# A change to a kernel

A Trainium2 kernel in raw Bass. Each change is traced through the code before it is run; then its result is given, and at the end why.

## The kernel

This version passes the check below. Parts that the changes do not touch are left out, as marked.

~~~python
from contextlib import ExitStack
import numpy as np
import concourse.bass as bass
from concourse import mybir
F32 = mybir.dt.float32
BF16 = mybir.dt.bfloat16
I32 = mybir.dt.int32
ALU = mybir.AluOpType
ACT = mybir.ActivationFunctionType
AX_X = mybir.AxisListType.X
P = 128
D = 128
BATCH, SEQ = 32, 64
TILES = BATCH * SEQ // P
CTX_D = 96
HEADS, HEAD_D = 16, 64
INNER = HEADS * HEAD_D
PAIRS = HEADS // 2
XHEADS, XHEAD_D = 4, 32
EXPERTS, HIDDEN = 16, 512
CAP = BATCH * SEQ // EXPERTS
SLOTS = EXPERTS * CAP
DEPTH = 6
WINDOW = 32
FF = D * 4 * 2 // 3
FF_CHUNKS = 3
GROUP = 4
LN_EPS = 1e-5
NORM_FLOOR = 1e-24
LN_SHIFT = 17
MASKED = -1e30
C_IDENT, C_SHIFT, C_TRI, C_ONES, C_MASK = 0, 128, 256, 384, 512
C_ROPE, C_EXPERT, C_END = 576, 832, 848
# ... lines 34 to 36 left out
    def __init__(self, sem, value):
        self.sem, self.value = sem, value
class Queue:
    def __init__(self, counts):
        self.steps, self.waited, self.counts = [], {}, counts
    def wait(self, *marks):
        for m in marks:
            if isinstance(m, (list, tuple)):
                self.wait(*m)
            elif m is not None and self.waited.get(m.sem, 0) < m.value:
                self.waited[m.sem] = m.value
                self.steps.append((None, m.sem, m.value))
    def do(self, instruction, sem=None, by=1):
        self.steps.append((instruction, sem, by))
        if sem is None:
            return None
        self.counts[sem] = self.counts.get(sem, 0) + by
        return Mark(sem, self.counts[sem])
    def play(self, engine, sems):
        for instruction, sem, value in self.steps:
            if instruction is None:
                engine.wait_ge(sems[sem], value)
            elif sem is None:
                instruction(engine)
            else:
                instruction(engine).then_inc(sems[sem], value)
class Ring:
    def __init__(self, buffers):
        self.buffers, self.free, self.turn = buffers, [[] for _ in buffers], -1
    def take(self):
        self.turn = (self.turn + 1) % len(self.buffers)
        free, self.free[self.turn] = self.free[self.turn], None
        assert free is not None, "a buffer is taken before its last use is written down"
        return self.turn, self.buffers[self.turn], free
    def done(self, n, *marks):
        self.free[n] = list(marks)
def build(nc, t, out):
    counts = {}
    pe, act, dve, pool, sp = (Queue(counts) for _ in range(5))
    ctx = ExitStack()
    with ctx:
        def sb(name, shape, dt=F32):
            return ctx.enter_context(nc.sbuf_tensor(name, shape, dt))
        x = sb("x", [P, TILES, D])
        x_in = sb("x_in", [P, TILES, D])
        ctx_t = sb("ctx_t", [CTX_D, BATCH * SEQ])
        const = sb("const", [P, C_END])
        cols = sb("cols", [P, B_END])
        rows = sb("rows", [1, R_END])
        scales = sb("scales", [P, 2, DEPTH, HEAD_D])
        rope = sb("rope", [P, DEPTH, 4, HEAD_D])
        ff_bias = sb("ff_bias", [P, DEPTH, D])
        tri_b = sb("tri_b", [P, P], BF16)
        ones_b = sb("ones_b", [P, P], BF16)
        w_in = [sb(f"w_in{n}", [P, 3 * INNER]) for n in range(2)]
        w_out = [sb(f"w_out{n}", [P, PAIRS, D]) for n in range(2)]
        w_ff1 = [sb(f"w_ff1{n}", [P, 2 * FF_CHUNKS, P]) for n in range(2)]
        w_ff2 = [sb(f"w_ff2{n}", [P, FF_CHUNKS, D]) for n in range(2)]
        wx = sb("wx", [P, 4, D])
        wg = sb("wg", [D, EXPERTS])
        def ring(name, n, shape, dt=F32):
            return Ring([sb(f"{name}{i}", shape, dt) for i in range(n)])
        r_stat = ring("stat", 8, [P, 12])
        r_xn = ring("xn", 4, [P, D])
        r_xt = ring("xt", 5, [P, P])
        r_raw = ring("raw", 2, [P, INNER])
        r_sq = ring("sq", 2, [P, INNER])
        r_cos = ring("cos", 4, [P, INNER])
        r_sin = ring("sin", 2, [P, INNER])
        r_norm = ring("norm", 2, [P, 3, 2, HEADS])
        wide_rings = {
            "q": ring("qt", 1, [P, PAIRS, P]), "k": ring("kt", 1, [P, PAIRS, P]), "v": ring("v", 4, [P, INNER]),
            "p": ring("p", 2, [P, INNER]), "pt": ring("pt", 1, [P, INNER]), "ot": ring("ot", 1, [P, PAIRS, P])}
        narrow_rings = {
            "q": ring("xqt", 2, [P, 1, P]), "k": ring("xkt", 2, [P, 1, P]), "v": ring("xv", 3, [P, D]),
            "p": ring("xp", 2, [P, 2 * P]), "pt": ring("xpt", 1, [P, 2 * P]), "ot": ring("xot", 1, [P, 1, P])}
        rings_of = {"A": wide_rings, "L": wide_rings, "X": narrow_rings}
        r_soft = ring("soft", 5, [P, 3 * HEADS])
        r_ffx = ring("ffx", 1, [P, GROUP * P])
        r_gate = ring("gate", 2, [P, GROUP * P])
        r_hid = ring("hid", 1, [P, FF_CHUNKS, GROUP * P])
        r_big = Ring([ctx.enter_context(nc.psum_tensor(f"big{i}", [P, 1024], F32)) for i in range(3)])
        r_small = Ring([ctx.enter_context(nc.psum_tensor(f"small{i}", [P, 512], F32)) for i in range(2)])
        ident = const[:, C_IDENT:C_IDENT + P]
        shift = const[:, C_SHIFT:C_SHIFT + P]
        ones_row = const[0:1, C_ONES:C_ONES + P]
        m_const = sp.do(lambda e: e.dma_start(const[:, :], t["const"]), "const_loaded", 16)
        x_loaded = []
        x_d = t["x"].rearrange("(t p) d -> p t d", p=P)
        for q in range(4):
            a, b = 4 * q, 4 * q + 4
            x_loaded += 4 * [sp.do(lambda e, a=a, b=b: e.dma_start(x[:, a:b, :], x_d[:, a:b, :]),
                                   f"x_loaded{q}", 16)]
        for n, name in enumerate(("wq", "wk", "wv")):
            k = D if n == 0 else CTX_D
            m_wa = sp.do(lambda e, n=n, k=k, name=name: e.dma_start(
                w_in[1][0:k, n * INNER:(n + 1) * INNER], t[name]), "first_weights", 16)
        m_wa = sp.do(lambda e: e.dma_start(
            w_out[1][:, :, :], t["wo"].rearrange("(j p) n -> p j n", p=P)), "first_weights", 16)
        m_ctx = sp.do(lambda e: e.dma_start(ctx_t[:, :], t["ctx_t"]), "context_loaded", 16)
        for dst, src in ((cols[:, :], t["cols"]), (rows[:, :], t["rows"]), (wx[:, :, :], t["wx"]),
                         (wg[:, :], t["wg"]), (scales[:, :, :, :], t["scales"].to_broadcast([P, 2, DEPTH, HEAD_D])),
                         (ff_bias[:, :, :], t["ff_bias"].to_broadcast([P, DEPTH, D]))):
            m_param = sp.do(lambda e, dst=dst, src=src: e.dma_start(dst, src), "parameters_loaded", 16)
        layer_free = [[], []]
        layer_loaded = {}
        def load_layer(n):
            b = n % 2
            sp.wait(layer_free[b])
            sem = f"layer_weights{b}"
            sp.do(lambda e: e.dma_start(w_in[b][:, :], t["wqkv"][n]), sem, 16)
            sp.do(lambda e: e.dma_start(w_out[b][:, :, :], t["lwo"][n].rearrange("(j p) n -> p j n", p=P)), sem, 16)
            sp.do(lambda e: e.dma_start(w_ff1[b][:, :, :], t["ff1"][n]), sem, 16)
            layer_loaded[n] = sp.do(lambda e: e.dma_start(
                w_ff2[b][:, :, :], t["ff2"][n].rearrange("(c p) n -> p c n", p=P)), sem, 16)
        load_layer(0)
        dve.wait(m_const)
        for dst, at, n in ((tri_b, C_TRI, P), (ones_b, C_ONES, P)):
            m_bf = dve.do(lambda e, dst=dst, at=at, n=n: e.tensor_copy(dst[:, :], const[:, at:at + n]), "bf16_constants")
        pool.wait(m_const, m_param)
        for n in range(DEPTH):
            for s in range(2):
                base = const[:, C_ROPE + 2 * s * HEAD_D:C_ROPE + 2 * (s + 1) * HEAD_D]
                m_rope = pool.do(lambda e, n=n, s=s, base=base: e.tensor_tensor(
                    rope[:, n, 2 * s, :], base[:, 0:HEAD_D], scales[:, s, n, :], ALU.mult), "rope_tables")
                half = HEAD_D // 2
                for h in range(2):
                    m_rope = pool.do(lambda e, n=n, s=s, base=base, h=h: e.tensor_tensor(
                        rope[:, n, 2 * s + 1, h * half:(h + 1) * half],
                        base[:, HEAD_D + h * half:HEAD_D + (h + 1) * half],
                        scales[:, s, n, (1 - h) * half:(2 - h) * half], ALU.mult), "rope_tables")
        x_ready = list(x_loaded)
        x_read = [[] for _ in range(TILES)]
        exp_tables = lambda: act.do(lambda e: e.preload_act_table_set("natural_log_exp_and_others"))
        exp_tables()
        def norm_factors(src, mark):
            sn, st, sfree = r_stat.take()
            dve.wait(mark, sfree)
            m = dve.do(lambda e: e.bn_stats(st[:, 0:6], src), "norm_stats")
            dve.wait(m)
            m = dve.do(lambda e: e.bn_aggr(st[:, 6:8], st[:, 0:6]), "norm_stats")
            act.wait(m)
            m = act.do(lambda e: e.activation(st[:, 8:9], st[:, 7:8], ACT.Ln, bias=st[:, 9:10]), "log")
            act.wait(m)
            m = act.do(lambda e: e.activation(st[:, 8:9], st[:, 8:9], ACT.Exp, scale=-0.5), "inverse_root")
            return sn, st, m
        def layer_norm(src, factors, place=None):
            sn, st, m = factors
            n, xn, free = r_xn.take() if place is None else (None, None, None)
            dve.wait(m, free)
            dst = xn[:, :] if place is None else place
            m = dve.do(lambda e: e.tensor_scalar(dst, src, st[:, 6:7], st[:, 8:9], ALU.subtract, ALU.mult),
                       "normalized")
            r_stat.done(sn, m)
            return n, xn, m
# ... lines 192 to 197 left out
        def transposed(src, mark):
            ps_n, ps, ps_free = r_small.take()
            pe.wait(mark, ps_free, m_const)
            m_read = pe.do(lambda e: e.transpose(ps[:, 0:P], src, ident), "tile_turned")
            n, xt, free = r_xt.take()
            act.wait(m_read, free)
            m = act.do(lambda e: e.activation(xt[:, :], ps[:, 0:P], ACT.Copy), "tile_copied")
            r_small.done(ps_n, m)
            return n, xt, m, m_read
        def evacuate(ps_n, ps, width, ring_to, mark, sem):
            n, dst, free = ring_to.take()
            flat = dst[:, :] if len(dst.shape) == 2 else dst[:, :, :].rearrange("p a b -> p (a b)")
            act.wait(mark, free)
            m = act.do(lambda e: e.activation(flat[:, 0:width], ps[:, 0:width], ACT.Copy), sem)
            r_big.done(ps_n, m)
            return n, dst, m
        def input_factors(s):
            i = s["tile"]
            s["factors"] = norm_factors(x[:, i, :], x_ready[i])
        def input_turn(s):
            n, xn, m = layer_norm(x[:, s["tile"], :], s["factors"])
            s["xt_n"], s["xt"], s["xt_m"], m_read = transposed(xn[:, :], m)
            r_xn.done(n, m_read)
        def input_layer(s):
            i = s["tile"]
            ps_n, ps, ps_free = r_small.take()
            pe.wait(x_ready[i], ps_free)
            pe.do(lambda e: e.matmul(ps[0:64, 0:P], x[:, i, 0:64], ident, start=True, stop=True))
            m = pe.do(lambda e: e.matmul(ps[64:128, 0:P], x[:, i, 64:128], shift, start=True, stop=True),
                      "shifted")
            x_read[i] = [m]
            n, xt, free = r_xt.take()
            act.wait(m, free)
            m = act.do(lambda e: e.activation(xt[:, :], ps[:, 0:P], ACT.Copy), "tile_copied")
            r_small.done(ps_n, m)
            s["xt_n"], s["xt"], s["xt_m"] = n, xt, m
        def project_cross(s, which):
            i, first = s["tile"], s["kind"] == "A"
            n_out = PAIRS if first else 1
            ps_n, ps, free = r_big.take()
            pe.wait(free, s["xt_m"], m_ctx, m_wa if first else m_param)
            if which == "q":
                rhs, k = s["xt"][:, :], D
            else:
                rhs, k = ctx_t[:, i * P:(i + 1) * P], CTX_D
            off = 0 if which == "q" else INNER
            for j in range(n_out):
                lhs = w_in[1][0:k, off + j * P:off + (j + 1) * P] if first else wx[0:k, 0 if which == "q" else 1, :]
                m = pe.do(lambda e, j=j, lhs=lhs: e.matmul(ps[:, j * P:(j + 1) * P], lhs, rhs, start=True, stop=True),
                          "cross_projected" if j == n_out - 1 else None)
            if which == "q":
                r_xt.done(s["xt_n"], m)
            s[which + "_n"], s[which], s[which + "_m"] = evacuate(
                ps_n, ps, n_out * P, rings_of[s["kind"]][which], m, which + "_ready")
        def project_cross_v(s):
            i, first = s["tile"], s["kind"] == "A"
            ps_n, ps, free = r_big.take()
            pe.wait(free, m_ctx, m_wa if first else m_param)
            lhs = ctx_t[:, i * P:(i + 1) * P]
            if first:
                for c in range(2):
                    m = pe.do(lambda e, c=c: e.matmul(ps[:, c * 512:(c + 1) * 512], lhs,
                                                      w_in[1][0:CTX_D, 2 * INNER + c * 512:2 * INNER + (c + 1) * 512],
                                                      start=True, stop=True), "v_projected" if c else None)
            else:
                m = pe.do(lambda e: e.matmul(ps[:, 0:D], lhs, wx[0:CTX_D, 2, :], start=True, stop=True), "v_projected")
            s["v_n"], s["v"], s["v_m"] = evacuate(ps_n, ps, INNER if first else D, rings_of[s["kind"]]["v"], m, "v_ready")
        def project_layer(s, which):
            b, col = s["layer"] % 2, {"q": 0, "k": 1, "v": 2}[which]
            ps_n, ps, free = r_big.take()
            pe.wait(free, s["xt_m"], layer_loaded[s["layer"]])
            for c in range(2):
                at = col * INNER + c * 512
                m = pe.do(lambda e, c=c, at=at: e.matmul(ps[:, c * 512:(c + 1) * 512], s["xt"][:, :],
                                                         w_in[b][:, at:at + 512], start=True, stop=True),
                          "rows_projected" if c else None)
            if which == "v":
                r_xt.done(s["xt_n"], m)
                s["v_n"], s["v"], s["v_m"] = evacuate(ps_n, ps, INNER, wide_rings["v"], m, "v_ready")
                return
            s[which + "_raw"] = evacuate(ps_n, ps, INNER, r_raw, m, "rows_raw")
        def rotate(s, which):
            col = "qk".index(which)
# ... lines 281 to 297 left out
        def square(s, which):
            raw_n, raw, raw_m, m_sin = s[which + "_raw"]
            sq_n, sq, sq_free = r_sq.take()
            act.wait(raw_m, sq_free)
            m = act.do(lambda e: e.activation(sq[:, :], raw[:, :], ACT.Square), "squared")
            r_raw.done(raw_n, m_sin, m)
            s[which + "_sq"] = (sq_n, sq, m)
        def sum_squares(s, which):
            sq_n, sq, m_sq = s[which + "_sq"]
            col = "qk".index(which)
            if col == 0:
                s["norm"] = r_norm.take()
            nm, n_free = s["norm"][1:]
            dve.wait(n_free, m_sq)
            s["norm_m"] = dve.do(lambda e: e.tensor_reduce(
                nm[:, 0, col, :], sq[:, :].rearrange("p (h d) -> p h d", d=HEAD_D), AX_X, ALU.add), "norm_summed")
            r_sq.done(sq_n, s["norm_m"])
        def inverse_norms(s):
            nm, m = s["norm"][1], s["norm_m"]
            dve.wait(m)
            m = dve.do(lambda e: e.tensor_scalar(nm[:, 0, :, :], nm[:, 0, :, :], NORM_FLOOR, None, ALU.max),
                       "norm_summed")
            act.wait(m)
            m = act.do(lambda e: e.activation(nm[:, 1, :, :], nm[:, 0, :, :], ACT.Ln, scale=2.0 ** LN_SHIFT), "log")
            act.wait(m)
            s["norm_m"] = act.do(lambda e: e.activation(nm[:, 2, :, :], nm[:, 1, :, :], ACT.Exp,
                                                        bias=floor_shift[:, :], scale=-0.5), "inverse_root")
        def scale_rows(s, which):
            c_n, cs, m_add = s[which + "_rows"]
            n_n, nm, _ = s["norm"]
            col = "qk".index(which)
            heads = lambda ap: ap.rearrange("p (h d) -> p h d", d=HEAD_D)
            pool.wait(m_add, s["norm_m"])
            m = pool.do(lambda e: e.tensor_tensor(
                heads(cs[:, :]), heads(cs[:, :]),
                nm[:, 2, col, :, None].to_broadcast([P, HEADS, HEAD_D]), ALU.mult), "rows_ready")
            if col == 1:
                r_norm.done(n_n, m)
            s[which + "_rows"][2] = m
        def turn(s, which):
            c_n, cs, m_rows = s[which + "_rows"]
            ps_n, ps, free = r_big.take()
            pe.wait(free, m_rows)
            for j in range(PAIRS):
                m = pe.do(lambda e, j=j: e.transpose(ps[:, j * P:(j + 1) * P], cs[:, j * P:(j + 1) * P], ident),
                          "rows_turned" if j == PAIRS - 1 else None)
            r_cos.done(c_n, m)
            s[which + "_n"], s[which], s[which + "_m"] = evacuate(
                ps_n, ps, INNER, wide_rings[which], m, which + "_ready")
        def scores(s):
            wide = s["kind"] != "X"
            pairs, hd = (PAIRS, HEAD_D) if wide else (XHEADS // 2, XHEAD_D)
            width, groups = pairs * P, pairs * 2
            masked = s["kind"] == "L"
            rings = rings_of[s["kind"]]
            step = P if wide else 512
            ps_n, ps, free = r_big.take()
            pe.wait(free, s["q_m"], s["k_m"])
            qt, kt = s["q"], s["k"]
            for n in range(pairs):
                for b in range(2):
                    for h in range(2):
                        j = (n + h * (pairs // 2)) % pairs if wide else n
                        if wide:
                            lo, jj = h * hd, j
                        else:
                            lo, jj = (2 * j + h) * hd, 0
                        last = n == pairs - 1 and b == 1 and h == 1
                        m = pe.do(lambda e, j=j, b=b, h=h, lo=lo, jj=jj: e.matmul(
                            ps[h * 64:h * 64 + 64, j * step + b * SEQ:j * step + (b + 1) * SEQ],
                            qt[lo:lo + hd, jj, b * SEQ:(b + 1) * SEQ], kt[lo:lo + hd, jj, b * SEQ:(b + 1) * SEQ],
                            start=True, stop=True), "scored" if last else None)
            rings["q"].done(s["q_n"], m)
            rings["k"].done(s["k_n"], m)
            scale = {"A": HEAD_D ** -0.5, "X": XHEAD_D ** -0.5, "L": 8.0}[s["kind"]]
            grouped = lambda ap: ap[:, 0:width].rearrange("p (g k) -> p g k", k=SEQ)
            p_n, p, p_free = rings["p"].take()
            t_n, sm, t_free = r_soft.take()
            score = ps[:, :].rearrange("p (j c) -> p j c", c=step)[:, 0:pairs, 0:P].rearrange(
                "p j (b k) -> p j b k", k=SEQ)
            by_pair = lambda ap: ap.rearrange("p (j b) -> p j b", b=2)
            dve.wait(m, t_free, p_free)
            if masked:
                out = p[:, 0:width].rearrange("p (j b k) -> p j b k", b=2, k=SEQ)
                m = dve.do(lambda e, score=score: e.tensor_tensor(
                    out, score, const[:, None, None, C_MASK:C_MASK + SEQ].to_broadcast([P, pairs, 2, SEQ]), ALU.add),
                    "masked")
                r_big.done(ps_n, m)
                score = out
                dve.wait(m)
            m = dve.do(lambda e: e.tensor_reduce(by_pair(sm[:, 0:groups]), score, AX_X, ALU.max), "row_max")
            dve.wait(m)
            m = dve.do(lambda e: e.tensor_tensor(
                p[:, 0:width].rearrange("p (j b k) -> p j b k", b=2, k=SEQ), score,
                by_pair(sm[:, 0:groups])[:, :, :, None].to_broadcast([P, pairs, 2, SEQ]), ALU.subtract),
                "max_subtracted")
            if not masked:
                r_big.done(ps_n, m)
            s["soft"] = (p_n, p, t_n, sm, m, width, groups, scale)
        def exponentials(s):
            p_n, p, t_n, sm, m, width, groups, scale = s["soft"]
            act.wait(m)
            s["exp_m"] = act.do(lambda e: e.activation(p[:, 0:width], p[:, 0:width], ACT.Exp, scale=scale),
                                "exponentials")
# ... lines 402 to 415 left out
        def turn_probabilities(s):
            p_n, p, width = s["soft"][0], s["soft"][1], s["soft"][5]
            rings = rings_of[s["kind"]]
            ps_n, ps, free = r_big.take()
            pe.wait(free, s["p_m"])
            for j in range(width // P):
                m = pe.do(lambda e, j=j: e.transpose(ps[:, j * P:(j + 1) * P], p[:, j * P:(j + 1) * P], ident),
                          "probabilities_turned" if j == width // P - 1 else None)
            rings["p"].done(p_n, m)
            s["pt_n"], s["pt"], s["pt_m"] = evacuate(ps_n, ps, width, rings["pt"], m, "pt_ready")
        def weigh(s):
            wide = s["kind"] != "X"
            pairs, hd = (PAIRS, HEAD_D) if wide else (XHEADS // 2, XHEAD_D)
            pt, v = s["pt"], s["v"]
            ps_n, ps, free = r_big.take()
            pe.wait(free, s["pt_m"], s["v_m"])
            for n in range(pairs):
                for h in range(2):
                    for b in range(2):
                        j = n
                        head = 2 * j + h
                        lo, at = (h * hd, b * 512 + j * SEQ) if wide else (head * hd, b * 512)
                        last = n == pairs - 1 and h == 1 and b == 1
                        m = pe.do(lambda e, j=j, b=b, h=h, head=head, lo=lo, at=at: e.matmul(
                            ps[lo:lo + hd, at:at + SEQ],
                            v[b * SEQ:(b + 1) * SEQ, head * hd:(head + 1) * hd],
                            pt[b * SEQ:(b + 1) * SEQ, j * P + h * SEQ:j * P + (h + 1) * SEQ],
                            start=True, stop=True), "weighed" if last else None)
            rings = rings_of[s["kind"]]
            rings["pt"].done(s["pt_n"], m)
            rings["v"].done(s["v_n"], m)
            n_out = PAIRS if wide else 1
            s["o_n"], o, free = rings["ot"].take()
            s["o"] = o
            act.wait(m, free)
            s["o_m"] = act.do(lambda e: e.activation(
                o[:, 0:n_out, :].rearrange("p j (b q) -> p b j q", q=SEQ), ps[:, :].rearrange("p (b j q) -> p b j q", b=2, q=SEQ)[:, :, 0:n_out, :], ACT.Copy),
                "heads_ready")
            r_big.done(ps_n, s["o_m"])
        def output(s):
            i, kind = s["tile"], s["kind"]
            o = s["o"]
            ps_n, ps, free = r_small.take()
            pe.wait(free, s["o_m"], m_const, m_param)
            if kind != "L":
                at = R_BO0 if kind == "A" else R_BO1
                pe.do(lambda e: e.matmul(ps[:, 0:D], ones_row, rows[:, at:at + D], start=True, stop=False))
            n_in = 1 if kind == "X" else PAIRS
            for j in range(n_in):
                w = {"A": lambda j: w_out[1][:, j, :], "X": lambda j: wx[:, 3, :],
                     "L": lambda j: w_out[s["layer"] % 2][:, j, :]}[kind](j)
                m = pe.do(lambda e, j=j, w=w: e.matmul(ps[:, 0:D], o[:, j, :], w, start=(j == 0 and kind == "L"),
                                                       stop=(j == n_in - 1)), "output_projected" if j == n_in - 1 else None)
            rings_of[kind]["ot"].done(s["o_n"], m)
            dve.wait(m, x_read[i], x_ready[i])
            x_ready[i] = dve.do(lambda e: e.tensor_tensor(x[:, i, :], x[:, i, :], ps[:, 0:D], ALU.add), "x_updated")
            r_small.done(ps_n, x_ready[i])
            if kind == "X":
                dve.wait(x_ready[i])
                s["kept"] = dve.do(lambda e: e.tensor_copy(x_in[:, i, :], x[:, i, :]), "x_kept")
                s["factors"] = norm_factors(x[:, i, :], x_ready[i])
            s["done"] = m
        def enter_layers(s):
            i = s["tile"]
            dve.wait(s["kept"])
            x_ready[i] = layer_norm(x[:, i, :], s["factors"], place=x[:, i, :])[2]
        def ff_input(s):
            i = s["tile"]
            ps_n, ps, free = r_small.take()
            pe.wait(x_ready[i], free)
# ... lines 486 to 491 left out
            r_small.done(ps_n, m1)
            pool.wait(m2, x_read[i], m_param)
            s["biased"] = pool.do(lambda e: e.tensor_tensor(
                x[:, i, :], x[:, i, :], ff_bias[:, s["layer"], :], ALU.add), "bias_added")
            s["xs"] = (n, xs, norm_factors(xs[:, :], m2))
        def ff_norm(s):
            n, xs, factors = s["xs"]
            xn_n, xn, m = layer_norm(xs[:, :], factors)
            r_xs.done(n, m)
            s["xn"] = (xn_n, xn, m)
        def ff_turn(s):
# ... lines 503 to 508 left out
            if k == 0:
                g["fx_n"], g["fx"], g["fx_free"] = r_ffx.take()
            act.wait(m, g["fx_free"], m_param)
            fx = g["fx"]
            g["fx_m"] = act.do(lambda e: e.activation(
# ... lines 514 to 516 left out
        def ff_hidden(s):
# ... lines 518 to 543 left out
            r_ffx.done(g["fx_n"], m)
        def ff_output(s):
            layer, i, g = s["layer"], s["tile"], s["group"]
            k, hid = i % GROUP, g["h"]
# ... lines 548 to 556 left out
            if k == GROUP - 1:
                r_hid.done(g["h_n"], m)
            if i == TILES - 1 and layer + 2 < DEPTH:
                layer_free[layer % 2] = [m]
                load_layer(layer + 2)
            if layer == DEPTH - 1:
                pool.wait(x_ready[i])
                m = pool.do(lambda e: e.tensor_tensor(x_in[:, i, :], x_in[:, i, :], x[:, i, :], ALU.add),
                            "result_ready")
                sp.wait(m)
                s["stored"] = sp.do(lambda e: e.dma_start(out[i * P:(i + 1) * P, :], x_in[:, i, :]), "stored", 16)
        r_xs = ring("xs", 2, [P, D])
        logits = sb("logits", [P, TILES, EXPERTS])
        work = ring("route_work", 2, [P, EXPERTS])
        onehot_b = sb("onehot_b", [P, TILES, EXPERTS], BF16)
        chosen_b = sb("chosen_b", [P, TILES, EXPERTS], BF16)
        top = sb("top", [P, 8, TILES])
        slot = sb("slot", [P, 2, TILES], I32)
        r_b2 = ring("moe_b2", 4, [1, D])
        zeros_n, zeros_buf, _ = r_hid.take()
        zeros = zeros_buf[:, 0:2, :].rearrange("p a b -> p (a b)")
        dispatched = t["dispatched"]
        answers = t["answers"]
        m_z = pool.do(lambda e: e.memset(zeros, 0.0), "zeros")
        sp.wait(m_z)
        d_v = dispatched.rearrange("(h p s) d -> h p (s d)", h=2, p=P)
        for h in range(2):
            m_clear = sp.do(lambda e, h=h: e.dma_start(d_v[h], zeros), "dispatch_cleared", 16)
        m_zero_row = sp.do(lambda e: e.dma_start(answers[SLOTS:SLOTS + 1, :], zeros_buf[0:1, 0, 0:D]), "zero_row", 16)
        r_hid.done(zeros_n, m_clear, m_zero_row)
        expert_w = {}
        def load_expert(e_id):
            n1, both, free1 = r_cos.take()
            n2, b2, free2 = r_b2.take()
            w1, w2 = both[:, 0:HIDDEN], both[:, HIDDEN:].rearrange("p (c d) -> p c d", d=D)
            sp.wait(free1, free2)
            sem = f"expert_weights{n1}"
            sp.do(lambda e: e.dma_start(w1, t["mw1"][e_id]), sem, 16)
            sp.do(lambda e: e.dma_start(b2[:, :], t["mb2"][e_id:e_id + 1, :]), sem, 16)
            m = sp.do(lambda e: e.dma_start(w2, t["mw2"][e_id].rearrange("(c p) d -> p c d", p=P)), sem, 16)
            expert_w[e_id] = (n1, w1, w2, n2, b2, m)
        for e_id in range(4):
            load_expert(e_id)
        def route_factors(s):
            i = s["tile"]
            s["factors"] = norm_factors(x[:, i, :], x_ready[i])
        def route_turn(s):
            i = s["tile"]
            s["kept"] = layer_norm(x[:, i, :], s["factors"], place=x_in[:, i, :])[2]
            s["rt_n"], s["rt"], s["rt_m"], _ = transposed(x_in[:, i, :], s["kept"])
        def route_logits(s):
            i = s["tile"]
            ps_n, ps, free = r_small.take()
            pe.wait(s["rt_m"], free, m_param)
            pe.do(lambda e: e.matmul(ps[:, 0:EXPERTS], s["rt"][:, :], wg[:, :], start=True, stop=False))
            m = pe.do(lambda e: e.matmul(ps[:, 0:EXPERTS], ones_row, rows[:, R_BG:R_BG + EXPERTS],
                                         start=False, stop=True), "logits_ready")
            r_xt.done(s["rt_n"], m)
            dve.wait(m)
            s["logits"] = dve.do(lambda e: e.tensor_copy(logits[:, i, :], ps[:, 0:EXPERTS]), "logits_copied")
            r_small.done(ps_n, s["logits"])
        def chain(fn, *marks):
            dve.wait(*marks)
            m = dve.do(fn, "routing")
            dve.wait(m)
            return m
# ... lines 623 to 637 left out
        def route_count(s):
            i = s["tile"]
            s["count_n"], ps, free = r_small.take()
            s["count"] = ps
            pe.wait(s["choice"], free, m_bf)
            pe.do(lambda e: e.matmul(ps[:, 0:EXPERTS], tri_b[:, :], onehot_b[:, i, :], start=True, stop=False))
            s["count_m"] = pe.do(lambda e: e.matmul(ps[:, 0:EXPERTS], ones_b[:, :], chosen_b[:, i, :],
                                                    start=False, stop=True), "earlier_counted")
# ... lines 646 to 667 left out
        dve.wait(m_chosen)
        def gates(tiles):
            whole = [P, TILES, EXPERTS]
            m = chain(lambda e: e.tensor_tensor(logits[:, :, :], logits[:, :, :],
                                                top[:, 0, :, None].to_broadcast(whole), ALU.subtract))
            act.wait(m)
            m = act.do(lambda e: e.activation(logits[:, :, :], logits[:, :, :], ACT.Exp), "gate_exponentials")
            chain(lambda e: e.tensor_reduce(top[:, 1, :], logits[:, :, :], AX_X, ALU.add), m)
            chain(lambda e: e.reciprocal(top[:, 2, :], top[:, 1, :]))
        QUARTER = EXPERTS // 4
        tokens, replies = [], []
        by_expert = lambda ap: ap.rearrange("(e p) d -> p e d", p=P)
        def load_tokens(tiles):
            sp.wait(tiles[-1]["dispatched"])
            for h in range(2):
                tokens.append(r_raw.take())
                replies.append(r_sin.take())
                for q in range(2):
                    first = (2 * h + q) * QUARTER
                    sp.wait(tokens[h][2])
                    m = sp.do(lambda e, h=h, q=q, first=first: e.dma_start(
                        tokens[h][1][:, q * QUARTER * D:(q + 1) * QUARTER * D].rearrange("p (e d) -> p e d", d=D),
                        by_expert(dispatched[first * CAP:(first + QUARTER) * CAP, :])), f"tokens_loaded{2 * h + q}", 16)
                    for s in experts[first:first + QUARTER]:
                        s["tokens_m"] = m
        def expert_turn(s):
            h, k = divmod(s["expert"], EXPERTS // 2)
            n, buf, _ = tokens[h]
            s["xt_n"], s["xt"], s["xt_m"], m = transposed(buf[:, k * D:(k + 1) * D], s["tokens_m"])
            if k == EXPERTS // 2 - 1:
                r_raw.done(n, m)
        def expert_hidden(s):
            w1, xt = expert_w[s["expert"]][1], s["xt"]
            ps_n, ps, free = r_big.take()
            pe.wait(free, s["xt_m"], expert_w[s["expert"]][5])
            for c in range(HIDDEN // P):
                m = pe.do(lambda e, c=c: e.matmul(
                    ps[:, c * P:(c + 1) * P], w1[:, c * P:(c + 1) * P], xt[:, :], start=True, stop=True),
                    "expert_hidden" if c == HIDDEN // P - 1 else None)
            r_xt.done(s["xt_n"], m)
            s["h_n"], hb, h_free = r_sq.take()
            s["h"] = hb
            act.wait(m, h_free, m_param)
            for c in range(HIDDEN // P):
                at = B_MOE1 + s["expert"] * (HIDDEN // P) + c
                m = act.do(lambda e, c=c, at=at: e.activation(
                    hb[:, c * P:(c + 1) * P], ps[:, c * P:(c + 1) * P], ACT.Relu, bias=cols[:, at:at + 1]),
                    "expert_relu")
            r_big.done(ps_n, m)
            s["h_m"] = m
        def expert_output(s):
            n1, _, w2, n2, b2, _ = expert_w[s["expert"]]
            hb = s["h"]
            ps_n, ps, free = r_small.take()
            pe.wait(free, s["h_m"])
            pe.do(lambda e: e.matmul(ps[:, 0:D], ones_row, b2[:, :], start=True, stop=False))
            for c in range(HIDDEN // P):
                m = pe.do(lambda e, c=c: e.matmul(
                    ps[:, 0:D], hb[:, c * P:(c + 1) * P], w2[:, c, :], start=False, stop=(c == HIDDEN // P - 1)),
                    "expert_output" if c == HIDDEN // P - 1 else None)
            r_b2.done(n2, m)
            r_cos.done(n1, m)
            r_sq.done(s["h_n"], m)
            h, k = divmod(s["expert"], EXPERTS // 2)
            n, y, y_free = replies[h]
            dve.wait(m, y_free)
            m = dve.do(lambda e: e.tensor_copy(y[:, k * D:(k + 1) * D], ps[:, 0:D]), "answer_copied")
            r_small.done(ps_n, m)
            if k % QUARTER == QUARTER - 1:
                first, at = s["expert"] + 1 - QUARTER, (k + 1 - QUARTER) * D
                act.wait(m)
                m = act.do(lambda e: e.dma_start(
                    by_expert(answers[first * CAP:(first + QUARTER) * CAP, :]),
                    y[:, at:at + QUARTER * D].rearrange("p (e d) -> p e d", d=D)), "answers_stored", 16)
                if k == EXPERTS // 2 - 1:
                    r_sin.done(n, m)
                answered.append(m)
            if s["expert"] + 4 < EXPERTS:
                load_expert(s["expert"] + 4)
        answered = []
        def fetch_answers(tiles):
            pool.wait(tiles[-1]["dispatched"], tiles[-1]["slot"], answered[-1], m_zero_row)
            for s in tiles:
                i = s["tile"]
                s["back"] = pool.do(lambda e, i=i: e.indirect_dma_start(
                    out=x_in[:, i, :], out_offset=None, in_=answers,
                    in_offset=bass.IndirectOffsetOnAxis(ap=slot[:, 1, i:i + 1], axis=0),
                    bounds_check=SLOTS, oob_is_err=False), f"answer_fetched{i}", 16)
        def add_answer(s):
            i = s["tile"]
            dve.wait(s["back"])
            x_ready[i] = dve.do(lambda e: e.scalar_tensor_tensor(
                out=x[:, i, :], in0=x_in[:, i, :], scalar=top[:, 2, i:i + 1], in1=x[:, i, :],
                op0=ALU.mult, op1=ALU.add), "x_updated")
        def run(stages):
            for step in range(max(len(items) + lag for _, items, lag in stages)):
                for stage, items, lag in stages:
                    if 0 <= step - lag < len(items):
                        stage(items[step - lag])
        project = lambda which: lambda s: (project_layer if s["kind"] == "L" else project_cross)(s, which)
        turn_of = lambda which: lambda s: turn(s, which)
        first = [{"kind": "A", "tile": i} for i in range(TILES)]
        run([
            (scores, first, 2),
            (route_logits, first, 5),
            (turn_probabilities, first, 3),
            (project("k"), first, 1),
            (route_choice, first, 5),
            (exponentials, first, 2),
            (input_factors, first, 0),
            (weigh, first, 3),
            (project("q"), first, 1),
            (normalize, first, 2),
            (route_factors, first, 4),
            (project_cross_v, first, 1),
            (input_turn, first, 0),
            (route_turn, first, 4),
            (route_count, first, 5),
            (route_slot, first, 5),
            (output, first, 3),
        ])
        layer_free[1] = [first[-1]["done"]]
        experts = [{"expert": n} for n in range(EXPERTS)]
        load_tokens(first)
        gates(first)
        run([
            (expert_turn, experts, 0),
            (expert_hidden, experts, 1),
            (expert_output, experts, 2),
        ])
        fetch_answers(first)
        load_layer(1)
        second = [{"kind": "X", "tile": i, "back": first[i]["back"]} for i in range(TILES)]
        groups = [[{} for _ in range(TILES // GROUP)] for _ in range(DEPTH)]
        layers = [{"kind": "L", "layer": n, "tile": i, "group": groups[n][i // GROUP]}
                  for n in range(DEPTH) for i in range(TILES)]
        start = 6
        of = lambda stage, which: lambda s: stage(s, which)
        run([
            (scores, layers, start + 2),
            (turn_probabilities, layers, start + 3),
            (add_answer, second, 0),
            (input_factors, second, 0),
            (scores, second, 3),
            (project("q"), layers, start),
            (ff_input, layers, start + 4),
            (exponentials, layers, start + 2),
            (exponentials, second, 3),
            (of(rotate, "q"), layers, start),
            (turn_probabilities, second, 4),
            (project("k"), layers, start),
            (normalize, layers, start + 2),
            (normalize, second, 3),
            (of(rotate, "k"), layers, start),
            (ff_norm, layers, start + 4),
            (of(square, "q"), layers, start),
            (weigh, layers, start + 3),
            (ff_hidden, layers, start + 5),
            (weigh, second, 4),
            (project("k"), second, 2),
            (project_cross_v, second, 2),
            (project("q"), second, 2),
            (project("v"), layers, start),
            (output, second, 4),
            (of(square, "k"), layers, start),
            (of(sum_squares, "q"), layers, start),
            (ff_output, layers, start + 8),
            (turn_of("q"), layers, start + 1),
            (turn_of("k"), layers, start + 1),
            (of(sum_squares, "k"), layers, start),
            (ff_turn, layers, start + 4),
            (inverse_norms, layers, start),
            (of(scale_rows, "q"), layers, start),
            (of(scale_rows, "k"), layers, start),
            (enter_layers, second, 4),
            (output, layers, start + 3),
            (input_turn, second, 1),
            (input_layer, layers, start - 1),
        ])
        sp.wait(layers[-1]["stored"])
        sems = {name: ctx.enter_context(nc.semaphore(name)) for name in counts}
        block = ctx.enter_context(nc.Block())
        @block.sync
        def _(e):
            sp.play(e, sems)
        @block.scalar
        def _(e):
            act.play(e, sems)
        @block.gpsimd
        def _(e):
            pool.play(e, sems)
        @block.vector
        def _(e):
            dve.play(e, sems)
        @block.tensor
        def _(e):
            pe.play(e, sems)
def shape_constants():
# ... lines 866 to 874 left out
    half = np.arange(0, HEAD_D, 2, dtype=f)
# ... lines 876 to 882 left out
    for s, sc in enumerate((scale, f(1.0) / scale)):
        block = np.concatenate([cos * sc, cos * sc, -sin * sc, sin * sc], 1)
        c[:, C_ROPE + 2 * s * HEAD_D:C_ROPE + 2 * (s + 1) * HEAD_D] = np.tile(block, (2, 1))
    c[:, C_EXPERT:C_EXPERT + EXPERTS] = np.arange(EXPERTS)
    return c
def kernel(**inputs):
# ... lines 889 to 902 left out
    wx = np.zeros((P, 4, D), np.float32)
# ... lines 904 to 920 left out
    t = {name: nc.dram_tensor(name + "_dram", a.shape, mybir.dt.from_np(a.dtype), kind="ExternalInput").ap()
         for name, a in arrays.items()}
    t["dispatched"] = nc.dram_tensor("dispatched", [SLOTS, D], F32, kind="Internal").ap()
    t["answers"] = nc.dram_tensor("answers", [SLOTS + 1, D], F32, kind="Internal").ap()
    out = nc.dram_tensor("out_dram", [BATCH * SEQ, D], F32, kind="ExternalOutput").ap()
# ... lines 926 to 929 left out
~~~

## The check

Each version is built for the chip and then run in the instruction-level simulator with its race detector on. The run must end, and the outputs must be finite and agree with the reference within bounds. A version can fail by a data race, a semaphore race, a deadlock, NaN or inf, wrong values, a read of memory that it has not written, or a refusal by the build. The simulator fills memory that was never written with NaN and refuses most reads of bytes that still belong to an earlier tile. The race detector takes semaphore waits and drains, with what follows from them, as order. Queue order serves between TensorE's matmuls and transposes, except in the row-tile case below; on another engine it does not order a compute instruction's write after an earlier compute instruction's read, whatever the distance. It also counts as data races, when nothing orders them, two engines on one PSUM bank and 32-partition quadrant, reads included; two matmuls from different row tiles of one tiling mode into one bank and quadrant; and two Pool instructions in which different Q7 cores both read or both write the same 16 partitions, the cores being counted from each operand's start partition. A wait on an engine's compute instruction covers its earlier compute instructions. Most reads of SBUF or PSUM bytes last written under another tensor's name are refused, padding included.

## Change 1, to the kernel above

~~~diff
--- before.py
+++ after.py
@@ -108,9 +108,11 @@
             "q": ring("qt", 1, [P, PAIRS, P]), "k": ring("kt", 1, [P, PAIRS, P]), "v": ring("v", 4, [P, INNER]),
             "p": ring("p", 2, [P, INNER]), "pt": ring("pt", 1, [P, INNER]), "ot": ring("ot", 1, [P, PAIRS, P])}
         narrow_rings = {
-            "q": ring("xqt", 2, [P, 1, P]), "k": ring("xkt", 2, [P, 1, P]), "v": ring("xv", 3, [P, D]),
+            "q": ring("xqt", 2, [P, 1, P]),
             "p": ring("xp", 2, [P, 2 * P]), "pt": ring("xpt", 1, [P, 2 * P]), "ot": ring("xot", 1, [P, 1, P])}
         rings_of = {"A": wide_rings, "L": wide_rings, "X": narrow_rings}
+        xk_all = sb("xk_all", [P, 1, BATCH * SEQ])
+        xv_all = sb("xv_all", [P, TILES * D])
         r_soft = ring("soft", 5, [P, 3 * HEADS])
         r_ffx = ring("ffx", 1, [P, GROUP * P])
         r_gate = ring("gate", 2, [P, GROUP * P])
@@ -120,24 +122,31 @@
         ident = const[:, C_IDENT:C_IDENT + P]
         shift = const[:, C_SHIFT:C_SHIFT + P]
         ones_row = const[0:1, C_ONES:C_ONES + P]
+        x_d = t["x"].rearrange("(t p) d -> p t d", p=P)
+        x_loaded = []
+        def load_x(q):
+            a, b = q * TILES // 4, (q + 1) * TILES // 4
+            m = sp.do(lambda e: e.dma_start(x[:, a:b, :], x_d[:, a:b, :]), f"x_loaded{q}", 16)
+            x_loaded.extend((b - a) * [m])
+        def load_first(queue, n, name):
+            k = D if n == 0 else CTX_D
+            return queue.do(lambda e: e.dma_start(w_in[1][0:k, n * INNER:(n + 1) * INNER], t[name]),
+                            f"first_{name}_loaded", 16)
+        m_wk = load_first(act, 1, "wk")
+        m_ctx = act.do(lambda e: e.dma_start(ctx_t[:, :], t["ctx_t"]), "context_loaded", 16)
+        load_x(0)
         m_const = sp.do(lambda e: e.dma_start(const[:, :], t["const"]), "const_loaded", 16)
-        x_loaded = []
-        x_d = t["x"].rearrange("(t p) d -> p t d", p=P)
-        for q in range(4):
-            a, b = 4 * q, 4 * q + 4
-            x_loaded += 4 * [sp.do(lambda e, a=a, b=b: e.dma_start(x[:, a:b, :], x_d[:, a:b, :]),
-                                   f"x_loaded{q}", 16)]
-        for n, name in enumerate(("wq", "wk", "wv")):
-            k = D if n == 0 else CTX_D
-            m_wa = sp.do(lambda e, n=n, k=k, name=name: e.dma_start(
-                w_in[1][0:k, n * INNER:(n + 1) * INNER], t[name]), "first_weights", 16)
-        m_wa = sp.do(lambda e: e.dma_start(
-            w_out[1][:, :, :], t["wo"].rearrange("(j p) n -> p j n", p=P)), "first_weights", 16)
-        m_ctx = sp.do(lambda e: e.dma_start(ctx_t[:, :], t["ctx_t"]), "context_loaded", 16)
+        m_wq = load_first(sp, 0, "wq")
+        m_wv = load_first(sp, 2, "wv")
+        load_x(1)
+        m_wo = sp.do(lambda e: e.dma_start(
+            w_out[1][:, :, :], t["wo"].rearrange("(j p) n -> p j n", p=P)), "first_wo_loaded", 16)
         for dst, src in ((cols[:, :], t["cols"]), (rows[:, :], t["rows"]), (wx[:, :, :], t["wx"]),
                          (wg[:, :], t["wg"]), (scales[:, :, :, :], t["scales"].to_broadcast([P, 2, DEPTH, HEAD_D])),
                          (ff_bias[:, :, :], t["ff_bias"].to_broadcast([P, DEPTH, D]))):
             m_param = sp.do(lambda e, dst=dst, src=src: e.dma_start(dst, src), "parameters_loaded", 16)
+        load_x(2)
+        load_x(3)
         layer_free = [[], []]
         layer_loaded = {}
         def load_layer(n):
@@ -235,14 +244,14 @@
             i, first = s["tile"], s["kind"] == "A"
             n_out = PAIRS if first else 1
             ps_n, ps, free = r_big.take()
-            pe.wait(free, s["xt_m"], m_ctx, m_wa if first else m_param)
             if which == "q":
-                rhs, k = s["xt"][:, :], D
+                rhs, k, off = s["xt"][:, :], D, 0
+                pe.wait(free, s["xt_m"], m_wq if first else m_param)
             else:
-                rhs, k = ctx_t[:, i * P:(i + 1) * P], CTX_D
-            off = 0 if which == "q" else INNER
+                rhs, k, off = ctx_t[:, i * P:(i + 1) * P], CTX_D, INNER
+                pe.wait(free, m_ctx, m_wk)
             for j in range(n_out):
-                lhs = w_in[1][0:k, off + j * P:off + (j + 1) * P] if first else wx[0:k, 0 if which == "q" else 1, :]
+                lhs = w_in[1][0:k, off + j * P:off + (j + 1) * P] if first else wx[:, 0, :]
                 m = pe.do(lambda e, j=j, lhs=lhs: e.matmul(ps[:, j * P:(j + 1) * P], lhs, rhs, start=True, stop=True),
                           "cross_projected" if j == n_out - 1 else None)
             if which == "q":
@@ -250,18 +259,38 @@
             s[which + "_n"], s[which], s[which + "_m"] = evacuate(
                 ps_n, ps, n_out * P, rings_of[s["kind"]][which], m, which + "_ready")
         def project_cross_v(s):
-            i, first = s["tile"], s["kind"] == "A"
+            i = s["tile"]
             ps_n, ps, free = r_big.take()
-            pe.wait(free, m_ctx, m_wa if first else m_param)
-            lhs = ctx_t[:, i * P:(i + 1) * P]
-            if first:
+            pe.wait(free, m_ctx, m_wv)
+            for c in range(2):
+                m = pe.do(lambda e, c=c: e.matmul(ps[:, c * 512:(c + 1) * 512], ctx_t[:, i * P:(i + 1) * P],
+                                                  w_in[1][0:CTX_D, 2 * INNER + c * 512:2 * INNER + (c + 1) * 512],
+                                                  start=True, stop=True), "v_projected" if c else None)
+            s["v_n"], s["v"], s["v_m"] = evacuate(ps_n, ps, INNER, wide_rings["v"], m, "v_ready")
+        def second_keys_and_values(tiles, half, which):
+            ps_n, ps, free = r_big.take()
+            pe.wait(free, m_ctx, m_param)
+            if which == "k":
+                dst = xk_all[:, 0, half * 1024:(half + 1) * 1024]
                 for c in range(2):
-                    m = pe.do(lambda e, c=c: e.matmul(ps[:, c * 512:(c + 1) * 512], lhs,
-                                                      w_in[1][0:CTX_D, 2 * INNER + c * 512:2 * INNER + (c + 1) * 512],
-                                                      start=True, stop=True), "v_projected" if c else None)
+                    at = half * 1024 + c * 512
+                    m = pe.do(lambda e, c=c, at=at: e.matmul(ps[:, c * 512:(c + 1) * 512], wx[0:CTX_D, 1, :],
+                                                             ctx_t[:, at:at + 512], start=True, stop=True),
+                              "second_projected" if c else None)
             else:
-                m = pe.do(lambda e: e.matmul(ps[:, 0:D], lhs, wx[0:CTX_D, 2, :], start=True, stop=True), "v_projected")
-            s["v_n"], s["v"], s["v_m"] = evacuate(ps_n, ps, INNER if first else D, rings_of[s["kind"]]["v"], m, "v_ready")
+                dst = xv_all[:, half * 1024:(half + 1) * 1024]
+                for c in range(TILES // 2):
+                    at = half * 1024 + c * P
+                    m = pe.do(lambda e, c=c, at=at: e.matmul(ps[:, c * D:(c + 1) * D], ctx_t[:, at:at + P],
+                                                             wx[0:CTX_D, 2, :], start=True, stop=True),
+                              "second_projected" if c == TILES // 2 - 1 else None)
+            act.wait(m)
+            m = act.do(lambda e: e.activation(dst, ps[:, :], ACT.Copy), "second_" + which)
+            r_big.done(ps_n, m)
+            for s in tiles[half * TILES // 2:(half + 1) * TILES // 2]:
+                i = s["tile"]
+                s[which] = xk_all[:, :, i * P:(i + 1) * P] if which == "k" else xv_all[:, i * D:(i + 1) * D]
+                s[which + "_m"] = m
         def project_layer(s, which):
             b, col = s["layer"] % 2, {"q": 0, "k": 1, "v": 2}[which]
             ps_n, ps, free = r_big.take()
@@ -368,7 +397,8 @@
                             qt[lo:lo + hd, jj, b * SEQ:(b + 1) * SEQ], kt[lo:lo + hd, jj, b * SEQ:(b + 1) * SEQ],
                             start=True, stop=True), "scored" if last else None)
             rings["q"].done(s["q_n"], m)
-            rings["k"].done(s["k_n"], m)
+            if wide:
+                rings["k"].done(s["k_n"], m)
             scale = {"A": HEAD_D ** -0.5, "X": XHEAD_D ** -0.5, "L": 8.0}[s["kind"]]
             grouped = lambda ap: ap[:, 0:width].rearrange("p (g k) -> p g k", k=SEQ)
             p_n, p, p_free = rings["p"].take()
@@ -443,7 +473,8 @@
                             start=True, stop=True), "weighed" if last else None)
             rings = rings_of[s["kind"]]
             rings["pt"].done(s["pt_n"], m)
-            rings["v"].done(s["v_n"], m)
+            if wide:
+                rings["v"].done(s["v_n"], m)
             n_out = PAIRS if wide else 1
             s["o_n"], o, free = rings["ot"].take()
             s["o"] = o
@@ -456,7 +487,7 @@
             i, kind = s["tile"], s["kind"]
             o = s["o"]
             ps_n, ps, free = r_small.take()
-            pe.wait(free, s["o_m"], m_const, m_param)
+            pe.wait(free, s["o_m"], m_const, m_param, m_wo)
             if kind != "L":
                 at = R_BO0 if kind == "A" else R_BO1
                 pe.do(lambda e: e.matmul(ps[:, 0:D], ones_row, rows[:, at:at + D], start=True, stop=False))
@@ -572,7 +603,8 @@
         chosen_b = sb("chosen_b", [P, TILES, EXPERTS], BF16)
         top = sb("top", [P, 8, TILES])
         slot = sb("slot", [P, 2, TILES], I32)
-        r_b2 = ring("moe_b2", 4, [1, D])
+        ffx_n, ffx_buf, _ = r_ffx.take()
+        r_b2 = Ring([ffx_buf[0:1, n * D:(n + 1) * D] for n in range(4)])
         zeros_n, zeros_buf, _ = r_hid.take()
         zeros = zeros_buf[:, 0:2, :].rearrange("p a b -> p (a b)")
         dispatched = t["dispatched"]
@@ -725,6 +757,7 @@
                 m = pe.do(lambda e, c=c: e.matmul(
                     ps[:, 0:D], hb[:, c * P:(c + 1) * P], w2[:, c, :], start=False, stop=(c == HIDDEN // P - 1)),
                     "expert_output" if c == HIDDEN // P - 1 else None)
+            s["output_m"] = m
             r_b2.done(n2, m)
             r_cos.done(n1, m)
             r_sq.done(s["h_n"], m)
@@ -745,9 +778,9 @@
             if s["expert"] + 4 < EXPERTS:
                 load_expert(s["expert"] + 4)
         answered = []
-        def fetch_answers(tiles):
+        def fetch_answers(tiles, takers):
             pool.wait(tiles[-1]["dispatched"], tiles[-1]["slot"], answered[-1], m_zero_row)
-            for s in tiles:
+            for s in takers:
                 i = s["tile"]
                 s["back"] = pool.do(lambda e, i=i: e.indirect_dma_start(
                     out=x_in[:, i, :], out_offset=None, in_=answers,
@@ -790,14 +823,19 @@
         experts = [{"expert": n} for n in range(EXPERTS)]
         load_tokens(first)
         gates(first)
+        second = [{"kind": "X", "tile": i} for i in range(TILES)]
+        for half in range(2):
+            second_keys_and_values(second, half, "k")
         run([
             (expert_turn, experts, 0),
             (expert_hidden, experts, 1),
             (expert_output, experts, 2),
         ])
-        fetch_answers(first)
+        r_ffx.done(ffx_n, experts[-1]["output_m"])
+        fetch_answers(first, second)
+        for half in range(2):
+            second_keys_and_values(second, half, "v")
         load_layer(1)
-        second = [{"kind": "X", "tile": i, "back": first[i]["back"]} for i in range(TILES)]
         groups = [[{} for _ in range(TILES // GROUP)] for _ in range(DEPTH)]
         layers = [{"kind": "L", "layer": n, "tile": i, "group": groups[n][i // GROUP]}
                   for n in range(DEPTH) for i in range(TILES)]
@@ -824,14 +862,12 @@
             (weigh, layers, start + 3),
             (ff_hidden, layers, start + 5),
             (weigh, second, 4),
-            (project("k"), second, 2),
-            (project_cross_v, second, 2),
             (project("q"), second, 2),
             (project("v"), layers, start),
             (output, second, 4),
             (of(square, "k"), layers, start),
+            (ff_output, layers, start + 8),
             (of(sum_squares, "q"), layers, start),
-            (ff_output, layers, start + 8),
             (turn_of("q"), layers, start + 1),
             (turn_of("k"), layers, start + 1),
             (of(sum_squares, "k"), layers, start),
~~~

### Trace

1. The diff in order.
   - `narrow_rings` loses "k" (`xkt`, 2) and "v" (`xv`, 3).
   - `xk_all` [128,1,2048] and `xv_all` [128,2048] are new.
   - First loads are split: `wk` and `ctx_t` go to the ACT queue, and `wq`, `wv`, `wo` get one semaphore each. The four x loads are spread out.
   - `project_cross` waits on `m_wq` or `m_wk`; `project_cross_v` becomes A-only and waits on `m_wv`.
   - `second_keys_and_values` is new (r_big, semaphores `second_projected`, `second_k`, `second_v`).
   - `scores` and `weigh` release the k and v rings only when `wide`.
   - `output` adds `m_wo`.
   - `r_b2` becomes four row slices of the `ffx` buffer, released after the experts.
   - `fetch_answers` writes "back" into `second`.
   - k halves are computed before the experts, v halves after.
   - Two second-block stages are removed; `ff_output` moves ahead of `sum_squares` q.

2. Space. The new pair costs 8192 + 8192 = 16384 bytes per partition. Removed: xkt 1024, xv 1536, moe_b2 2048, so 4608. Growth is 11776, large enough to add up.
   - x, x_in, ctx_t 24576; const 3392; scales 3072; rope 6144; ff_bias 3072; tri_b and ones_b 512: 40768.
   - w_in 24576, w_out 8192, w_ff1 6144, w_ff2 3072, wx 2048, wg 64: 44096, running 84864.
   - stat 384, xn 2048, xt 2560, raw 8192, sq 8192, cos 16384, sin 8192, norm 768: 46720, running 131584.
   - wide rings 4096+4096+16384+8192+4096+4096 = 40960, running 172544.
   - narrow left: xqt 1024, xp 2048, xpt 1024, xot 512 = 4608, running 177152.
   - soft 960, ffx 2048, gate 4096, hid 6144, xs 1024: 14272, running 191424.
   - logits 1024, work 128, onehot and chosen 1024, top 512, slot 128: 2816, running 194240.
   - xk_all and xv_all 16384: 210624.

   The Trainium skill's SBUF page gives 224 − 16 = about 208 KiB usable. That leaves about 2,200 for `cols`, `rows` and small unseen tensors. The printed row names (two output biases of 128, gate bias of 16) suggest 272 floats, 1088 bytes; `cols` holds at least 64 expert columns, 256 bytes. `B_END` and `R_END` are on left-out lines, so about 1 KiB of slack remains for them. Nothing printed exceeds the limit; this is the closest margin.

3. Does each moved first load have its own wait? "wk" lands in `w_in[1][0:96, 1024:2048]`; `project_cross` for k has `pe.wait(free, m_ctx, m_wk)`. "wq" lands in rows 0..127, columns 0..1023; the q branch waits `s["xt_m"], m_wq`. "wv" is read by `project_cross_v` after `pe.wait(free, m_ctx, m_wv)`. `w_out[1]` is read in `output` after `m_wo`. Each semaphore gets one increment of 16 and is waited on at 16, so no other DMA can fill the count. The old `m_wa` also gave `m_param` nothing: `route_logits` and `output` wait on `m_param` themselves, and second q waits on it through `m_wq if first else m_param`.

4. Do the x marks still match tiles? `load_x(0)`, (1), (2), (3) are called in that order, each extending by 4: q=0 gives a,b = 0,4; q=2 gives 8,12; q=3 gives 12,16. `x_ready = list(x_loaded)` is executed after all four, so it has 16 entries. The lambdas close over locals of each call. `const` now follows x0 on SP, but its readers wait: `dve.wait(m_const)`, `pool.wait(m_const, m_param)`, and `pe.wait(mark, ps_free, m_const)` in `transposed`.

5. Overwrite of `w_in[1]` by layer 1: `layer_free[1] = [first[-1]["done"]]` is the last A output matmul, behind every A projection on PE. The Trainium skill's TensorE page says matmuls complete in program order, so the mark covers those reads. PE had waited on all four weight loads before it, which also orders the ACT-issued DMA write against SP's later one. The new k and v projections read `wx` and `ctx_t`, not `w_in[1]`, so they need no place in `layer_free`.

6. `second_keys_and_values`, k, half 0: c=0, at=0 and c=1, at=512. `wx[0:96,1,:]` against `ctx_t[:, at:at+512]` gives [128,512] in one 2 KiB bank each, K=96 on both. Half 1: at=1024 and 1536, ending at 2048. v, half 0: c=0..7, at=0..896, output columns c*128, four per bank; half 1 ends at at=1920. Each matmul is a lone `start=True, stop=True` on its own columns, so clearing the bank's written bits harms no open sum. ACT waits `m`, copies all 1024 columns, and `r_big.done(ps_n, m)` names that copy. Both banks were fully written by these matmuls.

7. Are the r_big turns safe? Experts follow k: `expert_hidden` takes the next buffer with `free` being the ACT copy or an older mark, and PE waits on it. v follows the last `expert_hidden`, whose `done` is the last Relu. Removing two takes per step from the main run shifts the rotation of three, but all printed takes and their `done` sit in one stage call, and `free` carries the reader's mark. No assertion or bank conflict arises there.

8. Does the reader find its data? Tile 9 sits in half 1: the slice `tiles[8:16]` sets `s["k"] = xk_all[:, :, 1152:1280]`, shape [128,1,128], and `k_m`. `scores` reads `kt[lo:lo+32, 0, b*64:...]` after `pe.wait(free, s["q_m"], s["k_m"])`. `weigh` indexes `v[b*64:..., head*32:...]` of a [128,128] slice after `s["v_m"]`. Tile 0 uses columns 0..127 and tile 15 uses 1920..2047. The buffers are written once, so nothing needs release; `if wide:` guards both ring calls, since "k" and "v" no longer exist for X. Remaining uses of `rings_of[s["kind"]][which]` with k come only from kind A.

9. `ffx` as b2 storage. `r_ffx.take()` leaves the sole slot `None`; slices 0:128 to 384:512 are [1,128] at partition 0, the shape `ones_row` needs. Expert 0 uses slice 0, expert 4 reuses it: `sp.wait(free1, free2)` holds expert 0's output matmul. At the end, `r_ffx.done(ffx_n, experts[-1]["output_m"])` precedes the main run, so the take in `ff_turn` finds a list. `act.wait(m, g["fx_free"], m_param)` puts ACT's write behind expert 15's matmul and so behind all earlier PE readers and the DMAs PE waited on. The tensor name is the same throughout. `ff_hidden`'s reads are partly left out.

10. `fetch_answers(first, second)`: Pool still waits on `tiles[-1]` of first, `answered[-1]` and `m_zero_row`; `takers` supply `tile` 0..15, and `s["back"]` is set on the dictionaries `add_answer` reads. Gather i uses slot column i with its own semaphore. `second` exists before either call.

11. Moving `ff_output`: could it take a buffer still held? `sum_squares` touches sq and norm only; `ff_output`'s middle is left out, while its printed parts touch x, hid, x_in and `load_layer`. For tile 15 of layer n it runs at item 16n+15, lag start+8, step 16n+23+start; layer n+2 projects first at 16n+32+start, so `layer_loaded` is set in time. Norm writes keep `dve.wait(n_free, m_sq)`.

12. Can a wait cycle form? `Queue.do` returns a mark only after recording its instruction, and every new wait uses a mark recorded earlier in one sequential build, so every wait points backward. ACT's two initial DMAs have no waits.

13. Weighing. Races on weights, PSUM and ffx close on named waits. The riskiest new access is the b2 reuse of `ffx`, closed by `r_ffx.done(ffx_n, experts[-1]["output_m"])` and `fx_free`. The remaining doubt is SBUF size, about 1 KiB from the limit with two widths unseen. The forecast is a pass.

Verdict before the run: it passes the check (chance of passing: 87 in 100).

### Result

The version read memory that it had not written, or went out of bounds.

~~~text
RuntimeError: Attempt to read data for sbuf tensor rope (id: 13) accessed memory that's partially uninitialized
~~~

## Trying a fix

The message says that a read of `rope` (id 13) met bytes not all written. The rotation tables are written by lambdas that bind `n`, `s`, `base` and `h` as defaults but look up `half` in `build` when `play` runs them. `half = HEAD_D // 2` is 32 at recording. The added loops `for half in range(2):` stand in `build` itself and leave that name at 1. Each odd row, `rope[:, n, 2 * s + 1, ...]`, then gets only columns 0 and 1 of 64; source and destination slices shrink alike, so shapes still agree. A repair can leave `half` at 32 until play. Renaming both loop variables does so for every closure, including possible ones on left-out lines; binding a default in one lambda would keep 32 for that lambda only. The `half` parameter of `second_keys_and_values` is local and harmless.

~~~diff
--- before.py
+++ after.py
@@ -825,6 +825,6 @@
         gates(first)
         second = [{"kind": "X", "tile": i} for i in range(TILES)]
-        for half in range(2):
-            second_keys_and_values(second, half, "k")
+        for kv_part in range(2):
+            second_keys_and_values(second, kv_part, "k")
         run([
             (expert_turn, experts, 0),
@@ -834,6 +834,6 @@
         r_ffx.done(ffx_n, experts[-1]["output_m"])
         fetch_answers(first, second)
-        for half in range(2):
-            second_keys_and_values(second, half, "v")
+        for kv_part in range(2):
+            second_keys_and_values(second, kv_part, "v")
         load_layer(1)
         groups = [[{} for _ in range(TILES // GROUP)] for _ in range(DEPTH)]
~~~

With `half` still 32 at play, the two slices of each odd row cover columns 0 to 31 and 32 to 63, so `rope` is fully written. The patch adds no instruction, wait or byte, and the build already accepted the SBUF total. The remaining risk is a fault hidden behind this read: the layers' use of the released `ffx` buffer, or the moved `ff_output`, whose middle is left out. The printed marks cover both, so a pass is likely. Chance of passing: 92 in 100.

The patched version passed the check.

The run confirms that renaming both loop variables cures the fault; it adds no wait and gives up nothing of the change. It does not show that either rename alone would do, or that a left-out closure uses `half`, which was a guess. "The printed marks cover both" goes too far, since parts of `ff_hidden` and `ff_output` are left out. The patched version was not run on a chip.

## Why change 1 failed

The rule is Python's late binding, and it comes from the printed code: `Queue.do` stores a lambda, and a name that it takes from the enclosing function without binding it as a default has, when `play` runs it, the value that this function call last gave it; for `half` that function is `build`. Before the change no printed line in `build` rebinds `half` after `half = HEAD_D // 2`. Either added loop alone would end with 1, so both renames are needed.

A chip would be harmed too: the program itself omits those writes, so the tables would hold whatever SBUF held (not run).

The trace in hindsight. No step looked at the name of the new loop variable. Step 6 ran "k, half 0" and "Half 1", treating `half` only as the parameter of `second_keys_and_values`. Step 4 tested late binding, "The lambdas close over locals of each call", for `load_x` alone and did not carry the test to names that `build` already held.

The printed line `half = HEAD_D // 2`, the default list `n=n, s=s, base=base, h=h` without `half`, and `instruction(engine)` in `play` would have shown it before the run.

Step 13's "The riskiest new access is the b2 reuse of `ffx`" thus ranks the wrong place. Its remaining doubt, SBUF size, recounts to the same 210624 bytes; the patched version has the same buffers and builds, so that doubt was no fault. The sums in steps 2 and 11 recount correctly.

To carry over. When a builder stores lambdas and calls them at the end, check each new assignment in its outer scope, loop variables included, whether the name is new or not, against the names that earlier lambdas read without binding them as defaults. Such a rebinding changes instructions far from the edited lines.
